# A change to a kernel

A Trainium2 kernel in raw Bass. Each change is traced through the code before it is run; then its result is given, and at the end why.

## The inputs

From the reference program:

~~~python
kernel_name = 'mk_decoder_postln_d1_seqx_r4_8e2ea2'
~~~

The reference program's inputs, by name, type and shape:

~~~text
x: float32 [32, 256, 256]
ctx_1024: float32 [32, 77, 256]
L0_attn_w_qkv: float32 [256, 768]
L0_attn_b_qkv: float32 [768]
L0_attn_w_proj: float32 [256, 256]
L0_attn_b_proj: float32 [256]
L0_xattn_w_q: float32 [256, 1024]
L0_xattn_w_k: float32 [256, 1024]
L0_xattn_w_v: float32 [256, 1024]
L0_xattn_w_o: float32 [1024, 256]
L0_ffn_k0: bool [512, 1024]
L0_ffn_k1: bool [1024, 1024]
L0_ffn_k2: bool [1024, 256]
L0_ffn_s0: float32 []
L0_ffn_s1: float32 []
L0_ffn_s2: float32 []
~~~

## The kernel

This version passes the check below. Parts that the changes do not touch are left out, as marked.

~~~python
from contextlib import ExitStack
import concourse.bass as bass
from concourse import mybir
F32 = mybir.dt.float32
F32R = mybir.dt.float32r
F16 = mybir.dt.float16
BF16 = mybir.dt.bfloat16
U8 = mybir.dt.uint8
ALU = mybir.AluOpType
ACT = mybir.ActivationFunctionType
AX_X = mybir.AxisListType.X
P = 128
# ... lines 13 to 15 left out
def nth(i, per, k):
    return i * per + k
def decoder_layer(nc, x, ctx, w_qkv, b_qkv, w_proj, b_proj, w_q, w_k, w_v, w_o, k0, k1, k2, s0, s1, s2, out):
    B, S, D = x.shape
    SK = ctx.shape[1]
    H = 16
    HD = D // H
    XD = w_q.shape[1] // H
    F = k1.shape[0]
    KD = D // P
    TB = S // P
    NP = H // 2
    KX = w_q.shape[1] // P
    KF = F // P
# ... lines 30 to 32 left out
    ROW_M = 3 * HD
    KST = ROW_M + 1
    NQ = D // HD // 2
    with ExitStack() as stack:
        def sb(name, shape, dt):
            return stack.enter_context(nc.sbuf_tensor(name, shape, dt))
        def sem(name):
            return stack.enter_context(nc.semaphore(name))
        wqkv_h = sb("wqkv_h", [P, KD, 3 * D], F32R)
        wqkv_l = sb("wqkv_l", [P, KD, 3 * D], F32R)
# ... lines 43 to 46 left out
        wk = sb("wk", [P, KD, H * XD], F32)
        wv = sb("wv", [P, KD, H * XD], F32)
        wo_h = sb("wo_h", [P, KX, D], F32R)
        wo_l = sb("wo_l", [P, KX, D], F32R)
        w0 = sb("w0", [P, KD, F], F16)
        w1 = sb("w1", [P, KF, F], F16)
# ... lines 53 to 56 left out
        ident = sb("ident", [P, P], F32)
# ... lines 58 to 65 left out
        x_in = sb("x_in", [P, TB, D], F32)
        xb = sb("xb", [P, TB, D], F32)
        xt_h = sb("xt_h", [P, KD, S], F32R)
        xt_l = sb("xt_l", [P, KD, S], F32R)
        low = sb("low", [P, KX, S], F32R)
        q2_l = low
        high = sb("high", [P, KX, S], F32R)
# ... lines 73 to 79 left out
        qk_h = probs_flat[:, 0:4 * S].bitcast(F32R).rearrange("p (m t) -> p m t", m=4)
        qk_l = probs_flat[:, 4 * S:8 * S].bitcast(F32R).rearrange("p (m t) -> p m t", m=4)
        o_h = sb("o_h", [P, KD, S], F32R)
        o_l = sb("o_l", [P, KD, S], F32R)
        x1 = sb("x1", [P, TB, D], F32)
        c_in = sb("c_in", [SK, D], F32)
        ct = sb("ct", [P, KD, SK + 1], F32)
# ... lines 87 to 90 left out
        o_raw = o2[:, 0:4, :]
# ... lines 92 to 94 left out
        x2 = sb("x2", [P, TB, D], F32)
        x2t_h = sb("x2t_h", [P, KD, S], F16)
        x2t_l = sb("x2t_l", [P, KD, S], F16)
        r0_h = sb("r0_h", [P, KF, S], F16)
        r0_l = sb("r0_l", [P, KF, S], F16)
        r1_h = sb("r1_h", [P, KF, S], F16)
        r1_l = sb("r1_l", [P, KF, S], F16)
        y3 = sb("y3", [P, TB, D], F32)
        junk = sb("junk", [P, 2, 3 * P], BF16)
        row_max = sb("row_max", [P, TB, H], F32)
        row_max2 = sb("row_max2", [P, TB, P], F32)
        inv_s = row_max2[:].rearrange("p b h -> p (b h)")
        head_rows = sb("head_rows", [P, S], F32R)
        neg_max = head_rows[0:H, :]
        neg_max2 = head_rows
        inv_h = head_rows
        stats = sb("stats", [P, 3, TB, 6], F32)
        mv = sb("mv", [P, 3, TB, 2], F32)
        var_eps = sb("var_eps", [P, 3, TB], F32)
        rstd = sb("rstd", [P, 3, TB], F32)
        ps = stack.enter_context(nc.psum_tensor("ps", [P, 8, 512], F32))
        w_in = [sem(f"w_in{n}") for n in range(4)]
        wkv_in = sem("wkv_in")
        kb_in = sem("kb_in")
        small_in = sem("small_in")
        x_loaded = sem("x_loaded")
        c_loaded = sem("c_loaded")
# ... lines 122 to 128 stand in the diff
        w_high = sem("w_high")
        w_low = sem("w_low")
        w_bin = sem("w_bin")
        coef = sem("coef")
        pe_xt, pe_qk, pe_v, pe_x2t, pe_ct, pe_k2, pe_v2 = (sem("pe_" + n) for n in "xt qk v x2t ct k2 v2".split())
        pe_sq, pe_mt, pe_st, pe_pv, pe_pj, pe_x1t = (sem("pe_" + n) for n in "sq mt st pv pj x1t".split())
        pe_q2, pe_sq2, pe_mt2, pe_st2, pe_pv2, pe_iv, pe_wo = (
            sem("pe_" + n) for n in "q2 sq2 mt2 st2 pv2 iv wo".split())
        pe_z0, pe_z1, pe_z2 = (sem("pe_" + n) for n in "z0 z1 z2".split())
        a_xt, a_qk, a_x2t, a_ct, a_k2, a_v2, a_nm, a_p, a_o, a_oh, a_x1t, a_q2, a_nm2, a_p2, a_o2, a_ih, a_o2h, a_r0, a_r1 = (
            sem("a_" + n) for n in "xt qk x2t ct k2 v2 nm p o oh x1t q2 nm2 p2 o2 ih o2h r0 r1".split())
        d_xt, d_qk, d_v, d_x2t, d_k2, d_v2, d_mx, d_rc, d_on, d_ol, d_y1, d_x1, d_x1t, d_q2, d_mx2, d_is, d_il = (
            sem("d_" + n) for n in "xt qk v x2t k2 v2 mx rc on ol y1 x1 x1t q2 mx2 is il".split())
        d_o2, d_o2l, d_y2, d_x2, d_r0, d_r1, d_y3, d_out = (
            sem("d_" + n) for n in "o2 o2l y2 x2 r0 r1 y3 out".split())
        d_bn = [sem(f"d_bn{n}") for n in range(3)]
        d_ag = [sem(f"d_ag{n}") for n in range(3)]
        g_xb, g_p = sem("g_xb"), sem("g_p")
        passed_dve, passed_pool = sem("passed_dve"), sem("passed_pool")
        g_ve = [sem(f"g_ve{n}") for n in range(3)]
        g_rs = [sem(f"g_rs{n}") for n in range(3)]
# ... lines 150 to 152 left out
        def column_pieces(n, stage, dst):
            if n:
                return [(stage, dst[:])]
            pieces = [(stage[:, :, 2 * D:], dst[:, :, 2 * D:])]
            for kk in range(KD):
                for m in range(2 * KD):
                    src = stage[:, kk, (m // 2) * D:(m // 2 + 1) * D].rearrange("p (n e d) -> p e d n", e=2, d=HD)
# ... lines 160 to 167 stand in the diff
        kb1 = probs[:].rearrange("p a b -> p (a b)").bitcast(U8).rearrange("p (k n) -> p k n", k=KF)
        o2_flat = o2[:].rearrange("p a b -> p (a b)")
        stage_qkv = o2_flat[:, 0:KD * 3 * D].rearrange("p (k n) -> p k n", k=KD)
        stage_p = o2_flat[:, KD * 3 * D:].rearrange("p (k n) -> p k n", k=KD)
        stage_q = o2_flat.rearrange("p (k n) -> p k n", k=KD)
        stage_o = probs_flat.rearrange("p (k n) -> p k n", k=KX)
        split = ((stage_qkv, wqkv_h, wqkv_l), (stage_p, wp_h, wp_l), (stage_q, wq_h, wq_l), (stage_o, wo_h, wo_l))
        @block.sync
        def _(sp):
            sp.dma_start(x_in[:], x[0].rearrange("(b p) d -> p b d", p=P)).then_inc(x_loaded, 16)
            sp.dma_start(c_in[:], ctx[0]).then_inc(c_loaded, 16)
            sp.dma_start(stage_qkv, w_qkv.rearrange("(k p) n -> p k n", p=P)).then_inc(w_in[0], 16)
            sp.dma_start(stage_p, w_proj.rearrange("(k p) n -> p k n", p=P)).then_inc(w_in[1], 16)
            for m in range(2 * KD):
                src = b_qkv[(m // 2) * D:(m // 2 + 1) * D].rearrange("(p e d) -> e d p", e=2, d=HD)[m % 2]
                sp.dma_start(bias_qk[:, m:m + 1], src, allow_slow_non_contiguous=True).then_inc(small_in, 16)
            for b in range(TB):
                sp.dma_start(bias_v[:, b, :], b_qkv[2 * D:3 * D].partition_broadcast(P)).then_inc(small_in, 16)
                sp.dma_start(bias_p[:, b, :], b_proj.partition_broadcast(P)).then_inc(small_in, 16)
            for n, s in enumerate((s0, s1, s2)):
# ... lines 188 to 191 left out
            sp.dma_start(wk[:], w_k.rearrange("(k p) n -> p k n", p=P)).then_inc(wkv_in, 16)
# ... lines 193 to 198 left out
            def load(j):
                sp.wait_ge(pe_xt, nth(j, 1, 0))
                sp.wait_ge(g_xb, nth(j, 1, 0))
                sp.wait_ge(pe_ct, nth(j, 1, 0))
                sp.dma_start(x_in[:], x_rows[bass.ds(j * S, S), :].rearrange("(b p) d -> p b d", p=P))\
                  .then_inc(x_loaded, 16)
                sp.dma_start(c_in[:], ctx_rows[bass.ds(j * SK, SK), :]).then_inc(c_loaded, 16)
            def head_stacks(j):
                sp.wait_ge(a_qk, nth(j, 4, 4))
                sp.dma_start(qk_d[0], qk_h.bitcast(F32)).then_inc(qk_saved, 16)
                sp.wait_ge(d_qk, nth(j, 4, 4))
                sp.dma_start(qk_d[1], qk_l.bitcast(F32)).then_inc(qk_saved, 16)
                sp.wait_ge(qk_saved, nth(j, 32, 32))
                for dst, at, both, one, done in ((q_st, 0, HD, 0, q_stacked), (k_st, KD, 0, 2 * HD, k_stacked)):
                    for e in range(2):
                        src = qk_d[:, :, at + e, :].rearrange("a (d p) t -> (a d) p t", p=NP)
                        r = 64 * e + both
                        sp.dma_start(dst[r:r + 2 * HD, :, :].bitcast(F32), src).then_inc(done, 16)
                        r = 64 * e + one
                        sp.dma_start(dst[r:r + HD, :, :].bitcast(F32), src[0:HD]).then_inc(done, 16)
            def attention(i, first, f, more=True):
                if more:
                    load(i + 1)
                sp.wait_ge(a_nm, nth(i, 1, 1))
                sp.wait_ge(q_stacked, nth(i, 64, 64))
                for e in range(2):
                    sp.dma_start(q_st[64 * e + ROW_M:64 * e + ROW_M + 1, :, :].bitcast(F32),
# ... lines 226 to 236 stand in the diff
                    head_stacks(i + 1)
            def store(f):
                sp.wait_ge(d_out, nth(f, 2, 2))
# ... lines 240 to 243 left out
            with sp.Fori(1, B - 1) as i:
                attention(i, False, i - 1)
            attention(B - 1, False, B - 2, more=False)
            store(B - 1)
            sp.wait_ge(stored, 16 * B)
        @block.gpsimd
        def _(pool):
            pool.memset(ident[:], 0.0).then_inc(const_pool, 1)
# ... lines 252 to 254 left out
            pool.affine_select(out=ident[:], in_=ident[:], compare_op=ALU.not_equal, fill=1.0, base=0,
# ... lines 256 to 260 left out
            pool.affine_select(out=head_row[:], in_=head_row[:], compare_op=ALU.is_equal, fill=0.0, base=0,
                               pattern=[[-1, 4], [-32, 4], [0, SK + 1]], channel_multiplier=1).then_inc(const_pool, 1)
# ... lines 263 to 270 left out
            def biased(j):
                pool.wait_ge(x_loaded, nth(j, 16, 16))
                pool.tensor_tensor(xb[:], x_in[:], bias_p[:], ALU.add).then_inc(g_xb, 1)
            def attention(i, first, f, more=True):
                for n in range(NP):
                    pool.wait_ge(a_p, nth(i, NP, n + 1))
# ... lines 277 to 283 left out
                if not first:
                    inverse_deviation(2, f)
                inverse_deviation(1, i)
            def inverse_deviation(n, i):
                pool.wait_ge(d_ag[n], nth(i, 2, 2))
                pool.sem_inc(passed_pool, 1)
                pool.tensor_scalar(var_eps[:, n, :], mv[:, n, :, 1], EPS, None, ALU.add).then_inc(g_ve[n], 1)
# ... lines 291 to 294 left out
            with pool.Fori(1, B - 1) as i:
                attention(i, False, i - 1)
            attention(B - 1, False, B - 2, more=False)
            inverse_deviation(2, B - 1)
        @block.scalar
        def _(act):
            for n, (stage, high_part, _) in enumerate(split):
                act.wait_ge(w_in[n], 16)
                pieces = column_pieces(n, stage, high_part)
                for src, dst in pieces:
# ... lines 305 to 341 stand in the diff
                        act.wait_ge(pe_pv, nth(i, NP, n - 1))
                    b = 4 + 2 * (n % 2)
                    act.activation(pr[:, n % 2, :, :], ps[:, b:b + 2, P:512], ACT.Exp, scale=SELF_SCALE)\
                       .then_inc(a_p, 1)
                    if n in (5, NP - 1):
                        m = n // 6
                        act.wait_ge(pe_pv, nth(i, NP, 4 * m + 4))
                        act.activation(o_raw[:, 2 * m:2 * m + 2, :], ps[:, 2 + m, :], ACT.Copy).then_inc(a_o, 1)
# ... lines 350 to 362 stand in the diff
                act.wait_ge(pe_mt2, nth(i, 1, 1))
                act.activation(neg_max2[:], ps[:, 2, 0:S], ACT.Copy, scale=-1.0).then_inc(a_nm2, 1)
                if more:
                    transposed_x(i + 1)
                for u in range(5):
                    if u < 4:
                        for e in range(2):
                            act.wait_ge(pe_st2, nth(i, 8, 2 * u + e + 1))
                            if u >= 2:
# ... lines 372 to 382 stand in the diff
                    queries_keys(i + 1, 1)
                for u in range(4):
                    act.wait_ge(d_o2, nth(i, 4, u + 1))
                    act.activation(high[:, 2 * u:2 * u + 2, :], o2[:, 2 * u:2 * u + 2, :], ACT.Copy)\
                       .then_inc(a_o2h, 1)
            def transposed_x2(f):
                act.wait_ge(pe_x2t, nth(f, 1, 1))
                act.activation(x2t_h[:], ps[:, 3, :], ACT.Copy).then_inc(a_x2t, 1)
            transposed_x(0)
            queries_keys(0, 0)
            queries_keys(0, 1)
            attention(0, True, None)
            with act.Fori(1, B - 1) as i:
                attention(i, False, i - 1)
# ... lines 397 to 405 stand in the diff
            dve.memset(v[:], 1.0).then_inc(const_dve, 1)
            dve.memset(kbd_h[:].bitcast(F32), 0.0).then_inc(const_dve, 1)
            dve.memset(row_max2[:], 0.0).then_inc(const_dve, 1)
# ... lines 409 to 431 left out
            dve.tensor_tensor(w0[:], kb0[:, 0:KD, :], kb0[:, KD:2 * KD, :], ALU.subtract).then_inc(w_bin, 1)
            dve.tensor_scalar(w1[:], kb1, ffn_coef[:, 1:2], ffn_coef[:, 2:3], ALU.mult, ALU.add).then_inc(w_bin, 1)
            dve.tensor_scalar(w2[:], kb2, 2.0, -1.0, ALU.mult, ALU.add).then_inc(w_bin, 1)
            dve.wait_ge(w_bin, 1)
            dve.tensor_scalar(w0[:], w0[:], ffn_coef[:, 0:1], None, ALU.mult).then_inc(w_bin, 1)
# ... lines 437 to 441 left out
            def layer_norm_stats(n, y, i):
                for b in range(TB):
                    dve.bn_stats(stats[:, n, b, :], y[:, b, :]).then_inc(d_bn[n], 1)
                for b in range(TB):
                    dve.wait_ge(d_bn[n], nth(i, 2, b + 1))
                    dve.sem_inc(passed_dve, 1)
                    dve.bn_aggr(mv[:, n, b, :], stats[:, n, b, :]).then_inc(d_ag[n], 1)
            def layer_norm_apply(n, dst, y, done, i):
                dve.wait_ge(g_rs[n], nth(i, 1, 1))
# ... lines 451 to 459 stand in the diff
                bank = 4 + h % 4
                for b, keys in enumerate((slice(0, P), slice(S, 2 * S))):
                    k = 2 * h + b
                    width = (b + 1) * P
                    if not (isinstance(i, int) and i == 0 and k < 4):
                        dve.wait_ge(d_mx, nth(i, 2 * H, k - 3))
                    dve.sem_inc(passed_dve, 1)
                    dve.tensor_tensor_reduce(out=junk[:, h % 2, b * P:b * P + width], in0=ps[:, bank, keys],
                                             in1=causal[:, b * P:b * P + width], scale=1.0, scalar=LOWEST,
                                             op0=ALU.add, op1=ALU.max, accum_out=row_max[:, b, h:h + 1])\
                       .then_inc(d_mx, 1)
            def transposed_x(j):
                dve.wait_ge(a_xt, nth(j, 1, 1))
                dve.tensor_tensor(xt_l[:].rearrange("p a b -> p (a b)"), ps[:, 3, :],
# ... lines 474 to 489 stand in the diff
            def self_output_low(i, m):
                dve.wait_ge(a_oh, nth(i, 2, m + 1))
                dve.tensor_tensor(o_l[:, m, :], o_c[:, m, :], o_h[:, m, :].bitcast(F32), ALU.subtract).then_inc(d_ol, 1)
            def attention(i, first, f, first_f=False, more=True):
                for n in range(2):
                    for e in range(2):
# ... lines 496 to 521 stand in the diff
                dve.tensor_copy(v2[:, 512:1024], ps[0:SK, 7, :]).then_inc(d_v2, 1)
                dve.wait_ge(pe_pj, nth(i, 1, 1))
                dve.tensor_tensor(x1[:].rearrange("p a b -> p (a b)"), ps[:, 4, :],
                                  xb[:].rearrange("p a b -> p (a b)"), ALU.add).then_inc(d_y1, 1)
                dve.wait_ge(d_y1, nth(i, 1, 1))
# ... lines 527 to 533 stand in the diff
                        dve.wait_ge(a_q2, nth(i, 4, u + 1))
                        dve.tensor_tensor(q2_l[:, 2 * u:2 * u + 2, :].rearrange("p a b -> p (a b)"), ps[:, 6 + u % 2, :],
                                          q2_h[:, 2 * u:2 * u + 2, :].rearrange("p a b -> p (a b)").bitcast(F32),
                                          ALU.subtract).then_inc(d_q2, 1)
                    if u >= 1:
                        for t in (2 * u - 2, 2 * u - 1):
                            dve.wait_ge(pe_sq2, nth(i, KX, t + 1))
                            at = 64 * (t % 2) + t // 2
                            dve.tensor_reduce(row_max2[:, :, at:at + 33:32],
                                              ps[:, 4 + t % 2, :].rearrange("p (b e k) -> p b e k", b=2, e=2)[:, :, :, 0:SK],
                                              AX_X, ALU.max).then_inc(d_mx2, 1)
                if more:
                    transposed_x(i + 1)
                if not first:
                    ffn_sum(f, first_f)
# ... lines 549 to 553 left out
                if more:
                    queries_keys(i + 1, 0)
                    queries_keys(i + 1, 1)
                for u in range(5):
# ... lines 558 to 562 left out
                    if u < 2 and more:
                        queries_keys(i + 1, u + 2)
                    if u >= 1:
                        dve.wait_ge(a_o2h, nth(i, 4, u))
                        dve.tensor_tensor(low[:, 2 * u - 2:2 * u, :], o2[:, 2 * u - 2:2 * u, :],
                                          high[:, 2 * u - 2:2 * u, :].bitcast(F32), ALU.subtract).then_inc(d_o2l, 1)
# ... lines 569 to 575 stand in the diff
                layer_norm_apply(1, x2, x2, d_x2, i)
            def transposed_x2(f):
                dve.wait_ge(a_x2t, nth(f, 1, 1))
                dve.tensor_tensor(x2t_l[:].rearrange("p a b -> p (a b)"), ps[:, 3, :],
                                  x2t_h[:].rearrange("p a b -> p (a b)"), ALU.subtract).then_inc(d_x2t, 1)
            def ffn_sum(f, first_f):
                if not first_f:
                    dve.wait_ge(stored, nth(f, 16, 0))
                for b in range(TB):
                    dve.wait_ge(pe_z2, nth(f, 2, b + 1))
                    dve.scalar_tensor_tensor(y3[:, b, :], ps[:, b, 0:D], ffn_coef[:, 3:4], x2[:, b, :],
                                             ALU.mult, ALU.add).then_inc(d_y3, 1)
                dve.wait_ge(d_y3, nth(f, 2, 2))
# ... lines 589 to 592 left out
            for m in range(4):
                queries_keys(0, m)
            self_values(0)
            attention(0, True, None)
            attention(1, False, 0, first_f=True)
            with dve.Fori(2, B - 1) as i:
                attention(i, False, i - 1)
# ... lines 600 to 608 stand in the diff
        def _(pe):
            pe.wait_ge(const_pool, 14)
# ... lines 611 to 614 left out
            def transposes(src, bank, i, done):
                for kk in range(KD):
                    for b in range(TB):
# ... lines 618 to 626 stand in the diff
            def tokens_by_weights(dst, a_h, a_l, b, w_h, w_l, cols, blocks):
                rows = slice(b * P, (b + 1) * P)
                for kk in range(blocks):
                    for n, (a, w) in enumerate(((a_h, w_h), (a_l, w_h), (a_h, w_l))):
# ... lines 631 to 662 stand in the diff
                    pe.wait_ge(d_r1, nth(f, 4, 4))
                rows = slice(b * P, (b + 1) * P)
                for kk in range(KF):
                    pe.matmul(ps[:, b, 0:D], r1_h[:, kk, rows], w2[:, kk, :], start=kk == 0, stop=False)
                    last = pe.matmul(ps[:, b, 0:D], r1_l[:, kk, rows], w2[:, kk, :], start=False, stop=kk == KF - 1)
                last.then_inc(pe_z2, 1)
            def transposed_x2(f):
                pe.wait_ge(d_x2, nth(f, 2, 2))
                transposes(x2, 3, f, pe_x2t)
            def scores_by_query(i, h):
                if h >= 4:
                    pe.wait_ge(d_mx, nth(i, 2 * H, 2 * (h - 3)))
                rows = slice(64 * (h % 2), 64 * (h % 2) + ROW_M)
                for b in range(TB):
                    last = pe.matmul(ps[:, 4 + h % 4, b * S:(b + 1) * S], q_st[rows, h // 2, b * P:(b + 1) * P],
                                     k_st[rows, h // 2, :], start=True, stop=True)
                last.then_inc(pe_sq, 1)
            def scores_by_key(i, n):
                if n >= 2:
                    pe.wait_ge(a_p, nth(i, NP, n - 1))
                for e in range(2):
                    rows = slice(64 * e, 64 * e + KST)
# ... lines 685 to 688 left out
            def values(i, n):
                pe.wait_ge(g_p, nth(i, NP, n + 1))
                for e in range(2):
# ... lines 692 to 694 left out
                    rows = slice(32 * j, 32 * j + 32)
# ... lines 696 to 700 left out
            def cross_scores_by_query(i, t):
                if t >= 2:
                    pe.wait_ge(d_mx2, nth(i, KX, t - 1))
# ... lines 704 to 707 left out
            def cross_scores_by_key(i, u):
                if u >= 2:
                    pe.wait_ge(a_p2, nth(i, 8, 2 * u - 2))
                for e in range(2):
                    rows = slice(64 * e, 64 * e + 64)
                    for t in (2 * u, 2 * u + 1):
                        dst = ps[0:SK, 4 + 2 * (u % 2) + e, (t % 2) * S:(t % 2 + 1) * S]
                        pe.matmul(dst, kbd_h[:, t, e, 0:SK], q2_h[:, t, :], start=True, stop=False)
                        pe.matmul(dst, kbd_h[:, t, e, 0:SK], q2_l[:, t, :], start=False, stop=False)
                        pe.matmul(dst, k2_l[rows, t, 0:SK], q2_h[rows, t, :], start=False, stop=False)
                        last = pe.matmul(dst, head_row[:, t // 2, 2 * (t % 2) + e, 0:SK], neg_max2[:],
                                         start=False, stop=True)
                    last.then_inc(pe_st2, 1)
            def cross_values(i, u):
# ... lines 722 to 724 left out
                for t in (2 * u, 2 * u + 1):
                    for e in range(2):
                        p = probs[0:SK, 2 * (u % 2) + e, (t % 2) * S:(t % 2 + 1) * S]
                        pe.matmul(ps[64 * e:64 * e + 64, 2, (t % 2) * S:(t % 2 + 1) * S],
                                  v2[:, (2 * t + e) * XD:(2 * t + e + 1) * XD], p, start=True, stop=True)
                for t in (2 * u, 2 * u + 1):
                    for e in range(2):
                        p = probs[0:SK, 2 * (u % 2) + e, (t % 2) * S:(t % 2 + 1) * S]
                        j = (2 * t + e) % 4
# ... lines 734 to 750 stand in the diff
                if u >= 2:
                    pe.wait_ge(d_o2, nth(i, 4, u - 1))
                for t in (2 * u, 2 * u + 1):
                    dst = ps[:, 2 + u % 2, (t % 2) * S:(t % 2 + 1) * S]
                    seam = (2 * t + 1) * (SK + 1)
                    pair = head_row[:].rearrange("p u j k -> p (u j k)")[:, seam - XD:seam + XD]
# ... lines 757 to 804 stand in the diff
                                         start=kk == 0, stop=kk == KD - 1)
                    last.then_inc(pe_v2, 1)
                pe.wait_ge(a_oh, nth(i, 2, 2))
                pe.wait_ge(d_ol, nth(i, 2, 2))
                for b in range(TB):
                    last = tokens_by_weights(ps[:, 4, b * D:(b + 1) * D], o_h, o_l, b, wp_h, wp_l, slice(0, D), KD)
# ... lines 811 to 821 stand in the diff
                    if u < 4:
                        if u >= 2:
# ... lines 824 to 853 stand in the diff
                spread_inverse(i, 0)
                spread_inverse(i, 1)
                if more:
# ... lines 857 to 875 stand in the diff
            with pe.Fori(2, B - 1) as i:
                attention(i, False, i - 1)
# ... lines 878 to 886 stand in the diff
        "L0_xattn_w_k", "L0_xattn_w_v", "L0_xattn_w_o", "L0_ffn_k0", "L0_ffn_k1", "L0_ffn_k2", "L0_ffn_s0",
        "L0_ffn_s1", "L0_ffn_s2"]
def kernel(**inputs):
# ... lines 890 to 895 left out
    for name in _INS:
        a = _np.ascontiguousarray(inputs[name])
        arrays[f"in_{name}"] = a
        args.append(nc.dram_tensor(f"in_{name}", a.shape, _mybir.dt.from_np(a.dtype), kind="ExternalInput").ap())
    shape = tuple(inputs["x"].shape)
    args.append(nc.dram_tensor("out_0", shape, _mybir.dt.float32, kind="ExternalOutput").ap())
# ... lines 902 to 904 left out
~~~

## The check

Each version is built for the chip and then run in the instruction-level simulator with its race detector on. The run must end, and the outputs must be finite and agree with the reference within bounds. A version can fail by a data race, a semaphore race, a deadlock, NaN or inf, wrong values, a read of memory that it has not written, or a refusal by the build. The simulator fills memory that was never written with NaN and refuses most reads of bytes that still belong to an earlier tile.

## Change 1, to the kernel above

~~~diff
--- before.py
+++ after.py
@@ -122,7 +122,7 @@
         q_stacked = sem("q_stacked")
         k_stacked = sem("k_stacked")
         max_stacked = sem("max_stacked")
-        o_packed = sem("o_packed")
+        o_packed = [sem(f"o_packed{m}") for m in range(KD)]
         stored = sem("stored")
         const_pool = sem("const_pool")
         const_dve = sem("const_dve")
@@ -160,8 +160,7 @@
                     pieces.append((src[:, m % 2], dst[:, kk, m * P:(m + 1) * P].rearrange("p (d n) -> p d n", n=NP)))
             return pieces
         qk_d = nc.dram_tensor("qk_scratch", [2, P, 2 * KD, S], F32, kind="Internal").ap()
-        o_d = nc.dram_tensor("o_scratch", [KD, 2, P, S], F32, kind="Internal").ap()
-        qk_saved, o_saved = sem("qk_saved"), sem("o_saved")
+        qk_saved = sem("qk_saved")
         block = stack.enter_context(nc.Block())
         kb0 = r0_h[:].rearrange("p a b -> p (a b)").bitcast(U8).rearrange("p (k n) -> p k n", k=2 * KD)
         kb2 = r0_l[:].rearrange("p a b -> p (a b)").bitcast(U8)[:, 0:KF * D].rearrange("p (k n) -> p k n", k=KF)
@@ -226,11 +225,10 @@
                                  neg_max[e::2, :].bitcast(F32)).then_inc(max_stacked, 16)
                 for m in range(KD):
                     sp.wait_ge(a_o, nth(i, 2, m + 1))
-                    sp.dma_start(o_d[m].rearrange("e p t -> p e t"), o_raw[:, 2 * m:2 * m + 2, :]).then_inc(o_saved, 16)
-                    sp.wait_ge(o_saved, nth(i, 32, 16 * m + 16))
-                    rows = o_d[m].rearrange("e (r two) t -> two (e r) t", two=2)
                     for part, dst in ((1, s_c), (0, o_c)):
-                        sp.dma_start(dst[:, m, :], rows[part]).then_inc(o_packed, 16)
+                        for e in range(2):
+                            sp.dma_start(dst[64 * e:64 * e + 64, m, :], o_raw[part::2, 2 * m + e, :])\
+                              .then_inc(o_packed[m], 16)
                 if not first:
                     store(f)
                 if more:
@@ -305,37 +303,37 @@
                     last = act.activation(dst, src, ACT.Copy)
                 last.then_inc(w_high, 1)
             act.wait_ge(small_in, 16 * 11)
-            def relu(z, r_h, pe_z, done, low_done, f, u):
+            def relu(bank, r_h, pe_z, done, f, u):
                 act.wait_ge(pe_z, nth(f, 4, u + 1))
-                act.activation(r_h[:, 2 * u:2 * u + 2, :], ps[:, u % 2, :], ACT.Relu).then_inc(done, 1)
+                act.activation(r_h[:, 2 * u:2 * u + 2, :], ps[:, bank, :], ACT.Relu).then_inc(done, 1)
             def transposed_x(j):
                 act.wait_ge(pe_xt, nth(j, 1, 1))
                 act.activation(xt_h[:], ps[:, 3, :], ACT.Copy).then_inc(a_xt, 1)
+                act.wait_ge(pe_ct, nth(j, 1, 1))
+                act.activation(ct[:, :, 0:SK], ps[:, 2, 2 * P:].rearrange("p (k t) -> p k t", k=2)[:, :, 0:SK],
+                               ACT.Copy).then_inc(a_ct, 1)
             def queries_keys(j, u):
                 act.wait_ge(pe_qk, nth(j, 2, u + 1))
                 for m in (2 * u, 2 * u + 1):
-                    act.activation(qk_h[:, m, :], ps[:, 6 + u, (m % 2) * S:(m % 2 + 1) * S], ACT.Identity,
+                    act.activation(qk_h[:, m, :], ps[:, 4 + u, (m % 2) * S:(m % 2 + 1) * S], ACT.Identity,
                                    bias=bias_qk[:, m:m + 1]).then_inc(a_qk, 1)
             def attention(i, first, f, more=True):
-                act.wait_ge(pe_ct, nth(i, 1, 1))
-                act.activation(ct[:, :, 0:SK], ps[:, 2, 0:2 * P].rearrange("p (k t) -> p k t", k=2)[:, :, 0:SK],
-                               ACT.Copy).then_inc(a_ct, 1)
                 for n in range(2):
                     act.wait_ge(pe_k2, nth(i, 2, n + 1))
-                    src = ps[:, 6 + n, :].rearrange("p (m t) -> p m t", m=4)
+                    src = ps[:, 4 + n, :].rearrange("p (m t) -> p m t", m=4)
                     for e in range(2):
                         act.activation(kbd_h[64 * e:64 * e + 64, 4 * n:4 * n + 4, e, 0:SK],
                                        src[64 * e:64 * e + 64, :, 0:SK], ACT.Copy).then_inc(a_k2, 1)
                 if not first:
                     transposed_x2(f)
                     for u in range(4):
-                        relu(ps, r0_h, pe_z0, a_r0, d_r0, f, u)
-                    relu(ps, r1_h, pe_z1, a_r1, d_r1, f, 0)
-                    relu(ps, r1_h, pe_z1, a_r1, d_r1, f, 1)
+                        relu(u, r0_h, pe_z0, a_r0, f, u)
+                    relu(0, r1_h, pe_z1, a_r1, f, 0)
+                    relu(1, r1_h, pe_z1, a_r1, f, 1)
                 act.wait_ge(pe_mt, nth(i, 1, 1))
                 act.activation(neg_max[:], ps[0:H, 2, 0:S], ACT.Copy, scale=-1.0).then_inc(a_nm, 1)
                 if not first:
-                    relu(ps, r1_h, pe_z1, a_r1, d_r1, f, 2)
+                    relu(0, r1_h, pe_z1, a_r1, f, 2)
                 for n in range(NP):
                     act.wait_ge(pe_st, nth(i, NP, n + 1))
                     if n >= 2:
@@ -350,13 +348,13 @@
                 act.wait_ge(d_on, nth(i, 2, 1))
                 act.activation(o_h[:, 0, :], o_c[:, 0, :], ACT.Copy).then_inc(a_oh, 1)
                 if not first:
-                    relu(ps, r1_h, pe_z1, a_r1, d_r1, f, 3)
+                    relu(1, r1_h, pe_z1, a_r1, f, 3)
                 act.wait_ge(pe_v2, nth(i, 2, 1))
                 act.activation(v2[:, 0:512], ps[0:SK, 5, :], ACT.Copy).then_inc(a_v2, 1)
                 act.wait_ge(d_on, nth(i, 2, 2))
                 act.activation(o_h[:, 1, :], o_c[:, 1, :], ACT.Copy).then_inc(a_oh, 1)
                 act.wait_ge(pe_x1t, nth(i, 1, 1))
-                act.activation(xt_h[:], ps[:, 6, :], ACT.Copy).then_inc(a_x1t, 1)
+                act.activation(xt_h[:], ps[:, 3, :], ACT.Copy).then_inc(a_x1t, 1)
                 for u in range(4):
                     act.wait_ge(pe_q2, nth(i, 4, u + 1))
                     act.activation(q2_h[:, 2 * u:2 * u + 2, :], ps[:, 6 + u % 2, :], ACT.Copy).then_inc(a_q2, 1)
@@ -372,11 +370,11 @@
                                 act.wait_ge(pe_pv2, nth(i, 4, u - 1))
                             act.activation(probs[0:SK, 2 * (u % 2) + e, :], ps[0:SK, 4 + 2 * (u % 2) + e, :],
                                            ACT.Exp, scale=CROSS_SCALE).then_inc(a_p2, 1)
+                    if u == 4 and more:
+                        queries_keys(i + 1, 0)
                     if u >= 1:
                         act.wait_ge(pe_pv2, nth(i, 4, u))
                         act.activation(o2[:, 2 * u - 2:2 * u, :], ps[:, 2, :], ACT.Copy).then_inc(a_o2, 1)
-                if more:
-                    queries_keys(i + 1, 0)
                 act.wait_ge(d_is, nth(i, 1, 1))
                 act.activation(inv_h[:], inv_s, ACT.Copy).then_inc(a_ih, 1)
                 if more:
@@ -397,9 +395,9 @@
             attention(B - 1, False, B - 2, more=False)
             transposed_x2(B - 1)
             for u in range(4):
-                relu(ps, r0_h, pe_z0, a_r0, d_r0, B - 1, u)
+                relu(u, r0_h, pe_z0, a_r0, B - 1, u)
             for u in range(4):
-                relu(ps, r1_h, pe_z1, a_r1, d_r1, B - 1, u)
+                relu(u % 2, r1_h, pe_z1, a_r1, B - 1, u)
         @block.vector
         def _(dve):
             dve.memset(k_st[:].bitcast(F32), 1.0).then_inc(const_dve, 1)
@@ -451,9 +449,9 @@
                 for b in range(TB):
                     dve.tensor_scalar(dst[:, b, :], y[:, b, :], mv[:, n, b, 0:1], rstd[:, n, b:b + 1],
                                       ALU.subtract, ALU.mult).then_inc(done, 1)
-            def relu_low(r_h, r_l, high_done, done, f, u):
+            def relu_low(bank, r_h, r_l, high_done, done, f, u):
                 dve.wait_ge(high_done, nth(f, 4, u + 1))
-                dve.scalar_tensor_tensor(r_l[:, 2 * u:2 * u + 2, :], ps[:, u % 2, :].rearrange("p (a t) -> p a t", a=2),
+                dve.scalar_tensor_tensor(r_l[:, 2 * u:2 * u + 2, :], ps[:, bank, :].rearrange("p (a t) -> p a t", a=2),
                                          0.0, r_h[:, 2 * u:2 * u + 2, :], ALU.max, ALU.subtract).then_inc(done, 1)
             def self_max(i, h):
                 dve.wait_ge(pe_sq, nth(i, H, h + 1))
@@ -474,16 +472,16 @@
                                   xt_h[:].rearrange("p a b -> p (a b)").bitcast(F32), ALU.subtract).then_inc(d_xt, 1)
             def queries_keys(j, m):
                 dve.wait_ge(a_qk, nth(j, 4, 2 * (m // 2) + 2))
-                dve.scalar_tensor_tensor(qk_l[:, m, :], ps[:, 6 + m // 2, (m % 2) * S:(m % 2 + 1) * S],
+                dve.scalar_tensor_tensor(qk_l[:, m, :], ps[:, 4 + m // 2, (m % 2) * S:(m % 2 + 1) * S],
                                          bias_qk[:, m:m + 1], qk_h[:, m, :].bitcast(F32),
                                          ALU.add, ALU.subtract).then_inc(d_qk, 1)
             def self_values(j):
                 dve.wait_ge(pe_v, nth(j, 1, 1))
                 dve.tensor_tensor(v[:, :, :, 0::2].rearrange("p b h d -> p (b h) d"),
-                                  ps[:, 5, :].rearrange("p (m d) -> p m d", d=HD),
+                                  ps[:, 6, :].rearrange("p (m d) -> p m d", d=HD),
                                   bias_v[:].rearrange("p b (h d) -> p (b h) d", d=HD), ALU.add).then_inc(d_v, 1)
             def self_output(i, m):
-                dve.wait_ge(o_packed, nth(i, 64, 32 * m + 32))
+                dve.wait_ge(o_packed[m], nth(i, 64, 64))
                 dve.reciprocal(s_c[:, m, :], s_c[:, m, :]).then_inc(d_rc, 1)
                 dve.wait_ge(d_rc, nth(i, 2, m + 1))
                 dve.tensor_tensor(o_c[:, m, :], o_c[:, m, :], s_c[:, m, :], ALU.mult).then_inc(d_on, 1)
@@ -496,26 +494,26 @@
                         dve.wait_ge(a_k2, nth(i, 4, 2 * n + e + 1))
                         rows = slice(64 * e, 64 * e + 64)
                         dve.tensor_tensor(k2_l[rows, 4 * n:4 * n + 4, 0:SK],
-                                          ps[:, 6 + n, :].rearrange("p (m t) -> p m t", m=4)[rows, :, 0:SK],
+                                          ps[:, 4 + n, :].rearrange("p (m t) -> p m t", m=4)[rows, :, 0:SK],
                                           kbd_h[rows, 4 * n:4 * n + 4, e, 0:SK].bitcast(F32), ALU.subtract)\
                            .then_inc(d_k2, 1)
                 if not first:
                     transposed_x2(f)
                     for u in range(4):
-                        relu_low(r0_h, r0_l, a_r0, d_r0, f, u)
+                        relu_low(u, r0_h, r0_l, a_r0, d_r0, f, u)
                 for h in range(10):
                     self_max(i, h)
                 if not first:
-                    relu_low(r1_h, r1_l, a_r1, d_r1, f, 0)
+                    relu_low(0, r1_h, r1_l, a_r1, d_r1, f, 0)
                 for h in range(10, H):
                     self_max(i, h)
                 if not first:
-                    relu_low(r1_h, r1_l, a_r1, d_r1, f, 1)
-                    relu_low(r1_h, r1_l, a_r1, d_r1, f, 2)
+                    relu_low(1, r1_h, r1_l, a_r1, d_r1, f, 1)
+                    relu_low(0, r1_h, r1_l, a_r1, d_r1, f, 2)
                 self_output(i, 0)
                 self_output_low(i, 0)
                 if not first:
-                    relu_low(r1_h, r1_l, a_r1, d_r1, f, 3)
+                    relu_low(1, r1_h, r1_l, a_r1, d_r1, f, 3)
                 self_output(i, 1)
                 self_output_low(i, 1)
                 dve.wait_ge(pe_v2, nth(i, 2, 2))
@@ -527,7 +525,7 @@
                 layer_norm_stats(0, x1, i)
                 layer_norm_apply(0, x1, x1, d_x1, i)
                 dve.wait_ge(a_x1t, nth(i, 1, 1))
-                dve.tensor_tensor(xt_l[:].rearrange("p a b -> p (a b)"), ps[:, 6, :],
+                dve.tensor_tensor(xt_l[:].rearrange("p a b -> p (a b)"), ps[:, 3, :],
                                   xt_h[:].rearrange("p a b -> p (a b)").bitcast(F32), ALU.subtract).then_inc(d_x1t, 1)
                 for u in range(5):
                     if u < 4:
@@ -569,7 +567,7 @@
                 if more:
                     self_values(i + 1)
                 dve.wait_ge(pe_wo, nth(i, 1, 1))
-                dve.tensor_tensor(x2[:].rearrange("p a b -> p (a b)"), ps[:, 4, :],
+                dve.tensor_tensor(x2[:].rearrange("p a b -> p (a b)"), ps[:, 7, :],
                                   x1[:].rearrange("p a b -> p (a b)"), ALU.add).then_inc(d_y2, 1)
                 dve.wait_ge(d_y2, nth(i, 1, 1))
                 layer_norm_stats(1, x2, i)
@@ -600,9 +598,9 @@
             attention(B - 1, False, B - 2, more=False)
             transposed_x2(B - 1)
             for u in range(4):
-                relu_low(r0_h, r0_l, a_r0, d_r0, B - 1, u)
+                relu_low(u, r0_h, r0_l, a_r0, d_r0, B - 1, u)
             for u in range(4):
-                relu_low(r1_h, r1_l, a_r1, d_r1, B - 1, u)
+                relu_low(u % 2, r1_h, r1_l, a_r1, d_r1, B - 1, u)
             ffn_sum(B - 1, False)
             ffn_norm(B - 1)
         @block.tensor
@@ -618,9 +616,11 @@
                         last = pe.transpose(ps[:, bank, kk * S + b * P:kk * S + (b + 1) * P],
                                             src[:, b, kk * P:(kk + 1) * P], ident[:])
                 last.then_inc(done, 1)
-            def weights_by_tokens(dst, w_h, w_l, cols, a_h, a_l):
-                for kk in range(KD):
-                    for n, (w, a) in enumerate(((w_h, a_h), (w_h, a_l), (w_l, a_h))):
+            def weights_by_tokens(dst, w_h, w_l, cols, a_h, a_l, low_ready=None):
+                for n, (w, a) in enumerate(((w_h, a_h), (w_l, a_h), (w_h, a_l))):
+                    if n == 2 and low_ready:
+                        pe.wait_ge(*low_ready)
+                    for kk in range(KD):
                         last = pe.matmul(dst, w[:, kk, cols], a[:, kk, :], start=kk == 0 and n == 0,
                                          stop=kk == KD - 1 and n == 2)
                 return last
@@ -631,32 +631,31 @@
                         last = pe.matmul(dst, a[:, kk, rows], w[:, kk, cols], start=kk == 0 and n == 0,
                                          stop=kk == blocks - 1 and n == 2)
                 return last
-            def hidden(f, w, blocks, a_h, a_l, m):
-                for kk in range(blocks):
-                    pe.matmul(ps[:, (m // 2) % 2, (m % 2) * S:(m % 2 + 1) * S], w[:, kk, m * P:(m + 1) * P],
-                              a_h[:, kk, :], start=kk == 0, stop=False)
-                    last = pe.matmul(ps[:, (m // 2) % 2, (m % 2) * S:(m % 2 + 1) * S], w[:, kk, m * P:(m + 1) * P],
-                                     a_l[:, kk, :], start=False, stop=kk == blocks - 1)
-                return last
-            def layer0(f, u, first_f):
+            def layer0(f, u):
                 if u == 0:
                     pe.wait_ge(a_x2t, nth(f, 1, 1))
-                    pe.wait_ge(d_x2t, nth(f, 1, 1))
-                if u < 2:
-                    if not first_f:
-                        pe.wait_ge(d_y3, nth(f, 2, u - 1))
-                else:
-                    pe.wait_ge(d_r0, nth(f, 4, u - 1))
-                hidden(f, w0, KD, x2t_h, x2t_l, 2 * u)
-                hidden(f, w0, KD, x2t_h, x2t_l, 2 * u + 1).then_inc(pe_z0, 1)
-            def layer1(f, m):
+                for half, x2t in enumerate((x2t_h, x2t_l)):
+                    if u == 0 and half == 1:
+                        pe.wait_ge(d_x2t, nth(f, 1, 1))
+                    if u == 3 and half == 0:
+                        pe.wait_ge(d_x2t, nth(f, 1, 1))
+                    for m in (2 * u, 2 * u + 1):
+                        for kk in range(KD):
+                            last = pe.matmul(ps[:, u, (m % 2) * S:(m % 2 + 1) * S], w0[:, kk, m * P:(m + 1) * P],
+                                             x2t[:, kk, :], start=half == 0 and kk == 0, stop=half == 1 and kk == KD - 1)
+                last.then_inc(pe_z0, 1)
+            def layer1(f, q):
+                m, part = q // 4, q % 4
                 u = m // 2
-                if m == 0:
+                if q == 0:
                     pe.wait_ge(d_r0, nth(f, 4, 4))
-                if m % 2 == 0 and u >= 2:
+                if q % 8 == 0 and u >= 2:
                     pe.wait_ge(d_r1, nth(f, 4, u - 1))
-                last = hidden(f, w1, KF, r0_h, r0_l, m)
-                if m % 2:
+                for kk in (2 * part, 2 * part + 1):
+                    dst = ps[:, u % 2, (m % 2) * S:(m % 2 + 1) * S]
+                    pe.matmul(dst, w1[:, kk, m * P:(m + 1) * P], r0_h[:, kk, :], start=kk == 0, stop=False)
+                    last = pe.matmul(dst, w1[:, kk, m * P:(m + 1) * P], r0_l[:, kk, :], start=False, stop=kk == KF - 1)
+                if q % 8 == 7:
                     last.then_inc(pe_z1, 1)
             def layer2(f, b):
                 if b == 0:
@@ -734,17 +733,23 @@
                         last = pe.matmul(ps[32 * j:32 * j + 32, 3, 0:S], sum_col[:, u, :], p,
                                          start=u == 0, stop=u == 3)
                 last.then_inc(pe_pv2, 1)
-            def queries_keys(j):
-                pe.wait_ge(a_xt, nth(j, 1, 1))
-                pe.wait_ge(d_xt, nth(j, 1, 1))
-                for m in range(4):
-                    last = weights_by_tokens(ps[:, 6 + m // 2, (m % 2) * S:(m % 2 + 1) * S], wqkv_h, wqkv_l,
+            def transposed_inputs(j):
+                pe.wait_ge(x_loaded, nth(j, 16, 16))
+                transposes(x_in, 3, j, pe_xt)
+                pe.wait_ge(c_loaded, nth(j, 16, 16))
+                for kk in range(KD):
+                    last = pe.transpose(ps[:, 2, (2 + kk) * P:(2 + kk) * P + SK], c_in[:, kk * P:(kk + 1) * P],
+                                        ident[0:SK, 0:SK])
+                last.then_inc(pe_ct, 1)
+            def queries_keys(j, u):
+                for m in (2 * u, 2 * u + 1):
+                    last = weights_by_tokens(ps[:, 4 + m // 2, (m % 2) * S:(m % 2 + 1) * S], wqkv_h, wqkv_l,
                                              slice(m * P, (m + 1) * P), xt_h, xt_l)
                     if m % 2:
                         last.then_inc(pe_qk, 1)
             def self_values(j):
                 for b in range(TB):
-                    last = tokens_by_weights(ps[:, 5, b * D:(b + 1) * D], xt_h, xt_l, b, wqkv_h, wqkv_l,
+                    last = tokens_by_weights(ps[:, 6, b * D:(b + 1) * D], xt_h, xt_l, b, wqkv_h, wqkv_l,
                                              slice(2 * D, 3 * D), KD)
                 last.then_inc(pe_v, 1)
             def spread_inverse(i, u):
@@ -757,48 +762,46 @@
                     pe.matmul(dst, pair, inv_h[:], start=True, stop=False)
                     last = pe.matmul(dst, pair, inv_l[:], start=False, stop=True)
                 last.then_inc(pe_iv, 1)
+            LEAD = 0
             def attention(i, first, f, first_f=False, more=True):
-                pe.wait_ge(c_loaded, nth(i, 16, 16))
-                for kk in range(KD):
-                    last = pe.transpose(ps[:, 2, kk * P:kk * P + SK], c_in[:, kk * P:(kk + 1) * P], ident[0:SK, 0:SK])
-                last.then_inc(pe_ct, 1)
                 pe.wait_ge(a_ct, nth(i, 1, 1))
                 pe.wait_ge(d_qk, nth(i, 4, 4))
                 for m in range(KX):
                     for kk in range(KD):
-                        last = pe.matmul(ps[:, 6 + m // 4, (m % 4) * P:(m % 4) * P + SK], wk[:, kk, m * P:(m + 1) * P],
+                        last = pe.matmul(ps[:, 4 + m // 4, (m % 4) * P:(m % 4) * P + SK], wk[:, kk, m * P:(m + 1) * P],
                                          ct[:, kk, 0:SK], start=kk == 0, stop=kk == KD - 1)
                     if m % 4 == 3:
                         last.then_inc(pe_k2, 1)
                 if not first:
                     transposed_x2(f)
+                    if not first_f:
+                        pe.wait_ge(d_y3, nth(f, 2, 0))
                     for u in range(4):
-                        layer0(f, u, first_f)
+                        layer0(f, u)
                 pe.wait_ge(q_stacked, nth(i, 64, 64))
                 pe.wait_ge(k_stacked, nth(i, 64, 64))
+                pe.wait_ge(d_k2, nth(i, 4, 4))
                 pe.wait_ge(d_v, nth(i, 1, 1))
-                pe.wait_ge(d_k2, nth(i, 4, 4))
                 for h in range(H):
                     scores_by_query(i, h)
-                    if not first and h in (3, 6, 9, 12):
-                        layer1(f, h // 3 - 1)
+                    if not first and h >= LEAD:
+                        layer1(f, h - LEAD)
                 pe.wait_ge(d_mx, nth(i, 2 * H, 2 * H))
                 for b in range(TB):
                     last = pe.transpose(ps[0:H, 2, b * P:(b + 1) * P], row_max[:, b, :], ident[:])
                 last.then_inc(pe_mt, 1)
                 if not first:
-                    layer1(f, 4)
-                    layer1(f, 5)
+                    for q in range(H - LEAD, 24):
+                        layer1(f, q)
                 pe.wait_ge(max_stacked, nth(i, 32, 32))
                 pe.wait_ge(a_nm, nth(i, 1, 1))
                 for n in range(NP + 1):
                     if n < NP:
                         scores_by_key(i, n)
+                    if n < NP and not first:
+                        layer1(f, 24 + n)
                     if n >= 1:
                         values(i, n - 1)
-                if not first:
-                    layer1(f, 6)
-                    layer1(f, 7)
                 for n in range(2):
                     for kk in range(KD):
                         last = pe.matmul(ps[0:SK, 5 + 2 * n, :], ct[:, kk, 0:SK], wv[:, kk, n * 512:(n + 1) * 512],
@@ -811,11 +814,9 @@
                 last.then_inc(pe_pj, 1)
                 if not first:
                     layer2(f, 0)
-                    layer2(f, 1)
                 pe.wait_ge(d_x1, nth(i, 2, 2))
-                transposes(x1, 6, i, pe_x1t)
+                transposes(x1, 3, i, pe_x1t)
                 pe.wait_ge(a_x1t, nth(i, 1, 1))
-                pe.wait_ge(d_x1t, nth(i, 1, 1))
                 pe.wait_ge(a_v2, nth(i, 1, 1))
                 pe.wait_ge(d_v2, nth(i, 1, 1))
                 for u in range(5):
@@ -824,30 +825,35 @@
                             pe.wait_ge(d_q2, nth(i, 4, u - 1))
                         for t in (2 * u, 2 * u + 1):
                             last = weights_by_tokens(ps[:, 6 + u % 2, (t % 2) * S:(t % 2 + 1) * S], wq_h, wq_l,
-                                                     slice(t * P, (t + 1) * P), xt_h, xt_l)
+                                                     slice(t * P, (t + 1) * P), xt_h, xt_l,
+                                                     (d_x1t, nth(i, 1, 1)) if t == 0 else None)
                         last.then_inc(pe_q2, 1)
                     if u >= 1:
                         pe.wait_ge(a_q2, nth(i, 4, u))
                         cross_scores_by_query(i, 2 * u - 2)
                         cross_scores_by_query(i, 2 * u - 1)
+                if not first:
+                    layer2(f, 1)
                 pe.wait_ge(d_mx2, nth(i, KX, KX))
                 for b in range(TB):
                     last = pe.transpose(ps[:, 2, b * P:(b + 1) * P], row_max2[:, b, :], ident[:])
                 last.then_inc(pe_mt2, 1)
                 if more:
-                    pe.wait_ge(x_loaded, nth(i + 1, 16, 16))
-                    transposes(x_in, 3, i + 1, pe_xt)
+                    transposed_inputs(i + 1)
                 pe.wait_ge(a_nm2, nth(i, 1, 1))
                 pe.wait_ge(d_q2, nth(i, 4, 4))
                 for u in range(5):
                     if u < 4:
                         cross_scores_by_key(i, u)
                     if u == 1 and more:
+                        pe.wait_ge(a_ct, nth(i + 1, 1, 1))
                         pe.wait_ge(d_xt, nth(i + 1, 1, 1))
+                    if u == 4 and more:
+                        queries_keys(i + 1, 0)
                     if u >= 1:
                         cross_values(i, u - 1)
                 if more:
-                    queries_keys(i + 1)
+                    queries_keys(i + 1, 1)
                 pe.wait_ge(a_ih, nth(i, 1, 1))
                 pe.wait_ge(d_il, nth(i, 1, 1))
                 pe.wait_ge(a_o2, nth(i, 4, 4))
@@ -857,19 +863,21 @@
                     self_values(i + 1)
                 spread_inverse(i, 2)
                 spread_inverse(i, 3)
-                for b in range(TB):
-                    rows = slice(b * P, (b + 1) * P)
-                    for t in range(KX):
-                        if b == 0 and t % 2 == 0:
-                            pe.wait_ge(a_o2h, nth(i, 4, t // 2 + 1))
+                for t in range(KX):
+                    if t % 2 == 0:
+                        pe.wait_ge(a_o2h, nth(i, 4, t // 2 + 1))
+                    for n, (a, w) in enumerate(((high, wo_h), (high, wo_l), (low, wo_h))):
+                        if t % 2 == 0 and n == 2:
                             pe.wait_ge(d_o2l, nth(i, 4, t // 2 + 1))
-                        for n, (a, w) in enumerate(((high, wo_h), (low, wo_h), (high, wo_l))):
-                            last = pe.matmul(ps[:, 4, b * D:(b + 1) * D], a[:, t, rows], w[:, t, :],
+                        for b in range(TB):
+                            last = pe.matmul(ps[:, 7, b * D:(b + 1) * D], a[:, t, b * P:(b + 1) * P], w[:, t, :],
                                              start=t == 0 and n == 0, stop=t == KX - 1 and n == 2)
                 last.then_inc(pe_wo, 1)
-            pe.wait_ge(x_loaded, 16)
-            transposes(x_in, 3, 0, pe_xt)
-            queries_keys(0)
+            transposed_inputs(0)
+            pe.wait_ge(a_xt, 1)
+            pe.wait_ge(d_xt, 1)
+            queries_keys(0, 0)
+            queries_keys(0, 1)
             self_values(0)
             attention(0, True, None)
             attention(1, False, 0, first_f=True)
@@ -878,9 +886,9 @@
             attention(B - 1, False, B - 2, more=False)
             transposed_x2(B - 1)
             for u in range(4):
-                layer0(B - 1, u, False)
-            for m in range(KF):
-                layer1(B - 1, m)
+                layer0(B - 1, u)
+            for q in range(4 * KF):
+                layer1(B - 1, q)
             for b in range(TB):
                 layer2(B - 1, b)
 _INS = ["x", "ctx_1024", "L0_attn_w_qkv", "L0_attn_b_qkv", "L0_attn_w_proj", "L0_attn_b_proj", "L0_xattn_w_q",
~~~

### Trace

1. Hunks in order.
- `o_packed` becomes one semaphore per m; `o_d` and `o_saved` go.
- SP copies `o_raw` straight to `s_c` and `o_c`.
- ScalarE: relu takes a bank, `ct` moves into `transposed_x` and reads bank 2 upper half; queries/keys and k2 read banks 4/5, x1t bank 3; `queries_keys(i + 1, 0)` moves to u == 4.
- VectorE: matching banks, self values in 6, wo in 7.
- TensorE: `weights_by_tokens` is reordered, layer0 uses banks 0..3 by half, layer1 runs in quarters, `transposed_inputs` is new, layer2 and waits move, wo loops t, n, b.

2. Packing. The old row (e r) of part `two` was partition 2r+two of slot 2m+e. The new copy puts `o_raw[part::2, 2 * m + e, :]`, 64 rows, at 64e. It is the same map. Each m gets 2*2 copies of 16, hence 64, and `dve.wait_ge(o_packed[m], nth(i, 64, 64))` asks 64, 128, and so on. Both counts agree, and the wait is for the full total, so partial increments from several copies cannot meet it. `o_saved` leaves with its only wait.

3. `weights_by_tokens`. For one dst the order is (h,h), (l,h), (h,l), with start only at n=0, kk=0. m=2u finishes before m=2u+1 begins, so a start that clears the bank comes after the first group's last matmul. `low_ready` is waited at n == 2 before the first `xt_l` read; t=1 and later follow it on TensorE. Initial `a_xt` and `d_xt` waits cover `queries_keys(0, ...)`; later `d_xt` itself follows `a_xt` on VectorE.

4. layer1 quarters. m=q//4, part=q%4 walks kk 0..7, start at kk=0 and stop at kk=7. q=0..7 fills bank 0 with m=0 then m=1, and increments `pe_z1` at 7; q=8..15 fills bank 1; q=16 needs `d_r1` 1 and q=24 needs 2. With `LEAD = 0`, the h loop issues 0..15, then 16..23, then 24..31 with n=0..7. Between the quarters TensorE writes banks 4..7 or 2/3, never the open bank. For q=24, VectorE reaches `relu_low(1, ...)` after the 16 maxima, and ScalarE did relu 1 before waiting `pe_mt`. No cycle appears.

5. layer0, which opens two groups in one bank. The loops are `for half`, `for m in (2 * u, 2 * u + 1)`, `for kk`, with `start=half == 0 and kk == 0`. For u=0 and KD=2:
- half 0, m=0, kk=0: start, columns 0..255 of bank 0; kk=1 adds.
- half 0, m=1, kk=0: start, columns 256..511 of bank 0.
- half 1, m=0, kk=0: no start, columns 0..255.

Does the second start disturb the first group? The Trainium skill's PSUM page says first_mm clears the written bits over the whole 2 KiB bank on the quadrants written, not only its own columns. Both outputs cover 128 partitions. After the m=1 start, columns 0..255 have clear bits, so half 1, m=0, kk=0 overwrites the high product with `w0 * x2t_l`, and kk=1 adds to that. The even m of every u lose their whole `x2t_h` product. m=1 keeps its bits. Thus `ps[:, u, 0:S]` holds only the low residue, finite and far too small.

6. Does a line make good the loss? The removed `hidden` finished each m before the next. `relu` and `relu_low` read the bank after `pe_z0`; neither adds the high product. Four of eight hidden blocks are nearly zero, and layer1 consumes them for every batch, including the tail `layer0(B - 1, u)`.

7. wo has the same form: t, then n, then b inside, `start=t == 0 and n == 0`, bank 7. b=0 starts columns 0..255, b=1 starts 256..511 and clears b=0's bits. At n=1, b=0 overwrites, losing the `high[0] * wo_h[0]` term for the first 128 tokens. That is the largest term of t=0. It again gives finite, wrong numbers.

8. Bank 2 in `transposed_inputs(i + 1)`. TensorE increments `pe_mt2`, transposes `x_in` into bank 3, then writes `ps[:, 2, (2 + kk) * P:...]`. ScalarE meanwhile does `act.activation(neg_max2[:], ps[:, 2, 0:S], ...)` after `pe_mt2`. `pe.wait_ge(a_nm2, ...)` comes only after `transposed_inputs`. Columns are disjoint, but bank and quadrants are the same, and the PSUM page treats that as a collision if simultaneous. No wait orders them: x_loaded and c_loaded do not depend on a_nm2. Four fp32 transposes stand between, so an actual overlap depends on timing; a checker that goes by order at bank grain would report it. This remains a real possible first failure.

9. Other banks. `queries_keys(i + 1, 0)` writes bank 4 at u=4, after `cross_values(i, 2)`, whose opening waits are left out. Its ScalarE output lands in `qk_h`, over probs slots 0/1 (taking four slots of 512), last read by `cross_values(2)`, earlier in TensorE order than `pe_qk`. VectorE's `qk_l` falls over slots 2/3, which `cross_values(3)` reads; the lines before it (549 to 553) are left out, so nothing is claimed. layer0 u=3 waits `d_x2t` before overwriting bank 3. Bank 7 for wo follows the last exponentials, and `d_x2` precedes the next use. k2 in banks 4/5 waits `d_qk`. x1t in bank 3 is released by `d_x1t` before `x_in` is transposed there.

10. `ct` and `c_in`. `load(i + 1)` waits `pe_ct` i+1, given by `transposed_inputs(i)`. `ct` is rewritten after the wv matmuls of i, earlier on TensorE than `pe_ct` of i+1. `a_ct` is waited at u == 1 before `cross_values(0)` reuses bank 2. No deadlock results.

11. Weighing. The lost partial sums in layer0 and wo happen on every schedule, so wrong values are the forecast. The bank 2 pair of step 8 is possible, depending on how strictly disjoint columns are judged, and stands second.

Verdict before the run: it gives wrong values (chance of passing: 4 in 100).

### Result

The version failed with a data race.

~~~text
PsumBankConflict: PSUM bank conflict (core 0): Activation READ(ps) and the earlier PE WRITE(ps) both use PSUM bank 2, partitions 0-31, and nothing orders them: the earlier instruction is PE instruction #248 and engine Activation is only synchronized with PE instructions through #242.
Prior Instruction I-2415 :  PE Matmult out=[dt.float32@ps_set+1408:[[4096, 128], [1, 77]]] in=[dt.float32@ident_set:[[128, 77], [1, 77]], dt.float32@c_in_set+128:[[256, 77], [1, 128]]] start_tensor_calc=True stop_tensor_calc=True is_transpose=True tile_size=(128, 128) tile_position=(0, 0)  update:S[pe_ct]++1
Current Instruction I-496 : ACT Activation wait:S[pe_mt2]>=1 out=[dt.float32r@head_rows_set:[[256, 128], [1, 256]]] in=[dt.float32@ps_set+1024:[[4096, 128], [1, 256]], 0, -1, 0] func=ActivationFunctionType.Copy  update:S[a_nm2]++1
~~~

## Trying a fix

Step 8 found this: PE #248 is the `c_in` transpose with `pe_ct`; ScalarE's `neg_max2` read of bank 2 is synchronized only through #242. TensorE must wait `a_nm2` before `transposed_inputs(i + 1)`. Steps 5 and 7 hold: each bank needs one start for both halves.

~~~diff
--- before.py
+++ after.py
@@ -643,5 +643,6 @@
                         for kk in range(KD):
                             last = pe.matmul(ps[:, u, (m % 2) * S:(m % 2 + 1) * S], w0[:, kk, m * P:(m + 1) * P],
-                                             x2t[:, kk, :], start=half == 0 and kk == 0, stop=half == 1 and kk == KD - 1)
+                                             x2t[:, kk, :], start=half == 0 and kk == 0 and m % 2 == 0,
+                                             stop=half == 1 and kk == KD - 1)
                 last.then_inc(pe_z0, 1)
             def layer1(f, q):
@@ -839,7 +840,7 @@
                     last = pe.transpose(ps[:, 2, b * P:(b + 1) * P], row_max2[:, b, :], ident[:])
                 last.then_inc(pe_mt2, 1)
+                pe.wait_ge(a_nm2, nth(i, 1, 1))
                 if more:
                     transposed_inputs(i + 1)
-                pe.wait_ge(a_nm2, nth(i, 1, 1))
                 pe.wait_ge(d_q2, nth(i, 4, 4))
                 for u in range(5):
@@ -872,5 +873,5 @@
                         for b in range(TB):
                             last = pe.matmul(ps[:, 7, b * D:(b + 1) * D], a[:, t, b * P:(b + 1) * P], w[:, t, :],
-                                             start=t == 0 and n == 0, stop=t == KX - 1 and n == 2)
+                                             start=t == 0 and n == 0 and b == 0, stop=t == KX - 1 and n == 2)
                 last.then_inc(pe_wo, 1)
             transposed_inputs(0)
~~~

The read behind `a_nm2` depends only on `pe_mt2`, so waiting for it before the bank 2 transposes closes the conflict without a cycle. In layer0 and wo the single start clears the bank; the other half's first matmul finds clear bits, overwrites its own columns and later ones add. Risks are a check on start and stop pairing, and a hazard in left-out lines such as 549 to 553, which the first error hid. Both look smaller than the case for passing. Chance of passing: 82 in 100.

The patched version stopped with an error in the simulator.

~~~text
RuntimeError: I-2637: start=False matmul into ps outside an open accumulation group in that PSUM bank (none started, already stopped, or the data belongs to another group): missing start=True?
~~~

### A second try, on top of the first

The bank conflict is no longer reported; the first try's starts fell short because its stops were left alone. The message says that I-2637, with start=False, found no open group in its bank. In wo, at t=7 and n=2, b=0 carries `stop=True` and closes bank 7; b=1 follows with start=False. Counting from the `c_in` transpose, and taking left-out lines 722 to 724 to hold seven waits over four calls, I-2637 is likely that b=1 matmul, so the earlier b=1 matmuls were accepted. Layer0 has the same slip: at half 1 and kk=1 the even m stops before the odd m's two low matmuls. One group per bank needs one start and one stop, the stop on its last matmul. This keeps both interleavings.

~~~diff
--- before.py
+++ after.py
@@ -644,5 +644,5 @@
                             last = pe.matmul(ps[:, u, (m % 2) * S:(m % 2 + 1) * S], w0[:, kk, m * P:(m + 1) * P],
                                              x2t[:, kk, :], start=half == 0 and kk == 0 and m % 2 == 0,
-                                             stop=half == 1 and kk == KD - 1)
+                                             stop=half == 1 and kk == KD - 1 and m % 2 == 1)
                 last.then_inc(pe_z0, 1)
             def layer1(f, q):
@@ -873,5 +873,6 @@
                         for b in range(TB):
                             last = pe.matmul(ps[:, 7, b * D:(b + 1) * D], a[:, t, b * P:(b + 1) * P], w[:, t, :],
-                                             start=t == 0 and n == 0 and b == 0, stop=t == KX - 1 and n == 2)
+                                             start=t == 0 and n == 0 and b == 0,
+                                             stop=t == KX - 1 and n == 2 and b == TB - 1)
                 last.then_inc(pe_wo, 1)
             transposed_inputs(0)
~~~

Each shared bank now opens at its first matmul and closes at its last: b=1 in wo, odd m with kk=1 in layer0. The readers wait for `pe_wo` and `pe_z0`, which those last matmuls increment. The sums are unchanged, since the cleared bits still make each half's first product overwrite. What remains is a check that wants a stop for each range of columns, or a later hazard in the FFN part, which the last run had likely not reached. Chance of passing: 84 in 100.

The patched version passed the check.

The pass confirms one start and one stop per bank in `layer0` and wo; neither hunk was run alone, and the patched version was not run on a chip. It cures the faults and keeps both interleavings. The moved `a_nm2` wait also holds the four `x_in` transposes into bank 3, more order than bank 2 needs; a wait inside `transposed_inputs`, before the `c_in` transposes, would do for bank 2. The wait before `cross_scores_by_key` would have to stay as well, since the last `attention` makes no such call and its matmuls read `neg_max2`. The count to I-2637 rested on guessed left-out lines.

## Why change 1 failed

The deciding rule is in the first message: bank and partitions, unordered; disjoint columns do not excuse it. Before the change, the `c_in` transposes opened the next `attention`, after `pe.wait_ge(a_nm2, nth(i, 1, 1))`, and only the `x_in` transposes, into bank 3, stood ahead of that wait.

A chip is exposed too: the Trainium skill's PSUM page says a TensorE write and a ScalarE read in one bank and quadrant at once collide even at disjoint columns. Whether they overlap depends on timing.

The second run showed a rule of the simulator for matmuls written as here: one with start=False needs an open group in its bank, and where the halves share the bank and its quadrants, as in `layer0` and wo, a stop closes that group for all the columns. On the chip the page gives the stop flag no observable effect, so there the single start does the work: it clears the bits of the whole bank, and the other half's first product overwrites its own columns. The stops had to be moved for the check.

The trace in hindsight. Step 8 found the exact pair and its missing order, then step 11 called it "possible" and ranked it second. The stated race detector and the PSUM page's bank × quadrant rule pointed to order rather than to an actual overlap, and no wait ties the `c_in` transposes to `a_nm2`, so the pair is unordered on every schedule.

The ranking also skipped program order. `attention(0, True, None)` issues `transposed_inputs(i + 1)` before its wo loop, and it skips `layer0` altogether.

The lost sums of steps 5 and 7 follow from the PSUM page's rule that a start clears the whole bank's bits, but no run showed them: the first stopped at bank 2, and by the second each bank had a single start. Both steps looked at the starts alone. For this simulator the stops have to be traced as well, since the first half's stop leaves the second half's last matmuls outside an open group.

To carry over. When a TensorE write is moved ahead of a wait on another engine's read of PSUM, compare banks and quadrants rather than columns. If no wait orders the pair, count it as certain under this race detector, and rank it by where it first occurs in the program. Where two interleaved sums over disjoint columns share a bank and its quadrants, a single start, on the first matmul there, serves both. For matmuls written as here, this simulator also needs the group left open until the last matmul, so the only stop goes there.
